# A change to a kernel

A Trainium2 kernel in Tile for eight cores. Each change is traced through the code before it is run; then its result is given, and at the end why.

## The inputs

From the reference program:

~~~python
kernel_name = 'mk_adj_resnorm_d2_adj_r2_b83687'
~~~

The reference program's inputs, by name, type and shape, before any split over the cores:

~~~text
x: bfloat16 [16, 512, 128]
adj: bfloat16 [16, 512, 512]
L0_gnn_w_se: bfloat16 [3, 128]
L0_gnn_b_se: bfloat16 [3]
L0_gnn_conv1_w: bfloat16 [128, 128, 1]
L0_gnn_bn1_g: bfloat16 [128]
L0_gnn_bn1_b: bfloat16 [128]
L0_gnn_bn1_m: bfloat16 [128]
L0_gnn_bn1_v: bfloat16 [128]
L0_gnn_conv2_w: bfloat16 [128, 128, 17]
L0_gnn_bn2_g: bfloat16 [128]
L0_gnn_bn2_b: bfloat16 [128]
L0_gnn_bn2_m: bfloat16 [128]
L0_gnn_bn2_v: bfloat16 [128]
L0_gnn_w_msg: bfloat16 [128, 128]
L0_gnn_b_msg: bfloat16 [128]
L0_gnn_w_ih: bfloat16 [384, 256]
L0_gnn_b_ih: bfloat16 [384]
L0_gnn_w_hh: bfloat16 [384, 128]
L0_gnn_b_hh: bfloat16 [384]
L1_gnn_W: bfloat16 [128, 128]
L1_gnn_bW: bfloat16 [128]
L1_gnn_wai: bfloat16 [1, 128]
L1_gnn_bai: bfloat16 [1]
L1_gnn_waj: bfloat16 [1, 128]
L1_gnn_baj: bfloat16 [1]
~~~

## The kernel

This version passes the check below. Parts that the changes do not touch are left out, as marked.

~~~python
import concourse.tile as tile
from concourse import bass, mybir
from concourse.libnrt import ArmIdentity, fabric_of
AF = mybir.ActivationFunctionType
OP = mybir.AluOpType
ET = mybir.EngineType
BF = mybir.dt.bfloat16
I16 = mybir.dt.int16
F32 = mybir.dt.float32
F32R = mybir.dt.float32r
ALL = ("core_a", "core_b", "hbm")
NB, N, D, TAPS, PAD = 2, 512, 128, 17, 8
MASK_NEG, SINK_NEG = -9000000000000000.0, -1000000000.0
def input_shard_spec():
    return {"x": (ALL, None, None), "adj": (ALL, None, None)}
class Bank:
    def __init__(self, shape, dt, name):
        self.shape, self.dt, self.name = shape, dt, name
        self.users, self.ap, self.spare = 0, None, 0
class Step:
    def __init__(self, ways, reads, writes, bias, lag):
        self.tilt, self.hold, self.pick = 0, 0, -1
        self.ways, self.reads, self.writes, self.bias, self.lag = ways, reads, writes, bias, lag
        self.eng, self.cost, self.fn = ways[0]
        self.deps, self.succ = {}, []
        self.banks = [k for k in reads if isinstance(k, Bank)]
class Plan:
    LAT = {("PE", "PE"): 0, ("V", "V"): 127, ("A", "A"): 142, ("G", "G"): 98, ("G", "V"): 80, ("V", "G"): 190, ("V", "A"): 128,
           ("A", "V"): 152, ("A", "G"): 70, ("V", "PE"): 150, ("A", "PE"): 155}
    def __init__(self):
        self.steps, self.seen_w, self.seen_r, self.bias = [], {}, {}, 0
    def add(self, ways, reads=(), writes=(), lag=0):
        s = Step(ways, list(reads), list(writes), self.bias, lag)
        for k in s.reads:
            for w in self.seen_w.get(k, ()):
                s.deps[w] = True
        for k in s.writes:
            for r in self.seen_r.get(k, ()):
                s.deps[r] = True
            if isinstance(k, Bank):
                for w in self.seen_w.get(k, ()):
                    s.deps[w] = True
        for k in s.reads:
            self.seen_r.setdefault(k, []).append(s)
        for k in s.writes:
            if isinstance(k, Bank):
                self.seen_w[k] = [s]
                self.seen_r[k] = []
            else:
                self.seen_w.setdefault(k, []).append(s)
        for k in set(s.reads + s.writes):
            if isinstance(k, Bank):
                k.users += 1
        s.deps.pop(s, None)
        self.steps.append(s)
        return s
    def lat(self, a, b):
        return a.lag + self.LAT.get((a, b), 200 if a == "PE" else 170 if b == "PE" else 140)
    def order(self, arrivals, engine_free):
# ... lines 60 to 62 left out
        for s in steps:
            for d in s.deps:
                d.succ.append(s)
        for s in reversed(steps):
            s.rank = s.cost + max([s.lag + self.LAT.get((s.eng, t.eng), 150) + t.rank for t in s.succ], default=0)
        for s in steps:
            s.prio = s.rank + s.bias + s.tilt
            s.at = {}
            s.base = max([arrivals[k] for k in s.reads if k in arrivals], default=0)
            s.left = len(s.deps)
        left = {}
        for s in steps:
# ... lines 75 to 80 left out
        while todo:
            best = None
            for s in todo:
                need = [k for k in s.writes if isinstance(k, Bank) and k not in where]
                t0 = 0
                if need:
                    ok = [b for b in banks if b is not None]
                    if len(ok) <= max(k.spare for k in need):
                        continue
                    t0 = min(ok)
# ... lines 91 to 104 left out
            for k in need:
                i = min((b, i) for i, b in enumerate(banks) if b is not None)[1]
                banks[i] = None
                where[k] = i
                got.append((k, i))
            cost = w[1]
            if w[0] == "PE":
                tick = int((t + 1906) // 3413)
                cost *= 1.0 if ticks.get(tick - 1, 0) > 1570 else 1.62
                ticks[tick] = ticks.get(tick, 0) + w[1]
            end = t + cost
            free_at[w[0]] = end
            for k in s.banks:
                if k not in reader or reader[k][1] < end:
                    reader[k] = (w[0], end)
            end_all = max(end_all, end)
            out.append((s, w, t, got))
            todo.remove(s)
            for u in s.succ:
                for x in u.ways:
                    u.at[x[0]] = max(u.at.get(x[0], 0), end + s.lag + self.LAT.get((w[0], x[0]), 200 if w[0] == "PE" else 170 if x[0] == "PE" else 140))
                u.left -= 1
                if not u.left:
                    todo.append(u)
            for k in set(s.reads + s.writes):
                if isinstance(k, Bank):
                    left[k] -= 1
                    if not left[k]:
                        banks[where[k]] = end + 190
        assert len(out) == len(steps), "unplaced steps"
        return end_all, out
    def emit(self, order, alloc):
        for s, w, t, got in order:
            for k, i in got:
                k.ap = alloc(k, i)
            w[2]()
GH = "nmpT{}"
YH = "n{}"
GATE = (0, 0)
ONE_S = (1, 1)
ADD_M = (1, 1)
HALF = (1, 1)
ON_PE = (0, 1)
BIAS_Z = (0, 1)
SPLIT_Y = (0, 0)
TILT = [-337581, -337276, -336942, -336727, -346323, 163507, 165270, -191582, -257468, 136563, -296200, -248383, -245364, 141762, 90701, -241780, 38065, -258928, -133567, -242518, 108645, -217129, -409568, -250980, 58225, -245752, 113279, -245461, -267462, -244611, 49675, 35879, 82890, -131455, 54009, -122335, 41415, -312615, -12620, 71016, -255029, -7385, -208715, -220903, -330220, -200974, -324340, 118919, -322824, 98004, 101321, -204847, -342796, -321209, -388820, -298309, -348964, -240482, 1137, -165731, 55694, -222337, 70068, -263341, -149955, -247092, -350144, -219097, -286912, -348598, -156011, -353443, -246340, -286864, -248594, 92687, 110288, 114419, 24794, 36759, 36121, -250639, -291370, 4951, -396174, -133609, -118934, 25007, 80048, -166633, -130087, -385232, 105487, 34565, -307254, -3224, -138243, -230135, -238904, -125142, -140343, -364674, -247501, 78861, -174979, -234347, -7104, -233959, -268867, 86607, 6037, -35964, 111504, -320193, 101803, -237908, -322375, -321188, -233282, 25948, -4790, 7897, -129155, -155250, -113172, -218293, 1007, -151578, 113228, -24418, 91976, 109164, -121392, -267954, -267861, 7951, -266638, -160198, -150256, -313358, -160707, 115690, 116311, -240619, 113100, -24189, -134347, -296541, -154427, -119314, -403098, -292644, -291718, 135697, 107610, 6701, -285652, -114389, -359536, -292346, -323602, -161115, 42550, -213493, -220815, 116460, -119964, -174549, -353001, 106135, 99407, 47435, -2601, 22293, -180610, 9264, 35418, 109222, 91256, 6083, -360386, 124035, 56318, -211065, -359396, -291769, -163238, -160319, -163556, 93106, -207149, -361000, 121803, -306569, -157577, 155491, 110207, -310877, -455826, -229779, -454314, -40823, -277231, -198046, -107232, -210029, -204986, -14091, 175036, 66216, -249579, 176804, -16591, -246356, -246263, -369913, -191536, -253796, -141183, -237832, -292406, -153021, -138872, -242131, 82424, -91243, -259872, 113873, -25609, 104224, -238037, -279833, -279504, -389927, -423053, -295559, -413638, -259025, 17864, -313073, -153969, -237794, -388188, 81620, -319626, -279599, -416412, -232215, -254749, -179205, 52501, -247412, -99443, -234779, 48109, -333440, 144323, -316018, 161049, -280979, -315691, -315110, -402522, -254946, -234101, -205105, -224581, -184668, 25036, -162662, -299574, -286818, -203899, 174010, 130104, -168778, 35080, 348, -324344, -328105, 2450, -92179, 35166, -109033, -321777, -135479, -140573, 166456, -432658, -255727, 137525, 89197, -252604, -210988, -231658, 60823, 56669, -295170, 121701, -96534, -102588, 2182, -4842, 112701, 138048, 73659, 26442, 126465, 127388, -256748, 101637, -275439, -141604, -154202, -153916, 40392, -149292, -158891, -4052, -251109, 15618, -309730, -252619, 3185, 11655, -376366, -2946, -159107, 13148, -306556, -267286, -158095, 127243, -144245, 110281, -290507, -6972, 110482, -250248, -374184, -203391, -248480, 106121, -199443, 100531, 24286, -63481, -364756, -298961, -63995, -274640, -256843, -136039, -119084, 22568, -11475, 108916, -236671, 11446, -167302, -111724, -419348, -421639, 12861, -253481, -165668, -157892, 101315, -11978, -262065, 67308, -239171, -253797, -11812, 77552, -220014, -247080, -325622, 6564, 48864, -246338, 19838, -96311, 83400, -296342, -237977, -231924, -429541, -236835, 14759, -419257, -171961, -212988, -108216, -83041, -169077, -173568, -177972, -238293, -225789, -262771, -266017, -300597, 140255, -195113, 155842, 46718, 50712, -311317, -162617, 47155, 146801, -326467, 30172, -397877, -391502, 31750, -260157, -151646, 52515, -241210, -321721, -277816, -249635, 47634, -273777, 28969, 37409, 44740, -279664, 99015, -275258, -146006, -300737, -243520, -396940, -345845, 134232, -270288, -240460, 78077, 48739, -200473, 135185, -379624, -267679, 44908, 208532, 50672, 45241, -256651, 54752, -344624, 38113, 49834, -250683, 102569, -268039, 6519, -168031, 104307, -19051, -310394, -148592, -127763, -311012]
HOLD = [-29, 197, -283, 0, 0, 376, 1166, 633, 0, 392, 546, 1250, 596, 69, 121, 243, 127, 0, 880, -780, 0, -336, 233, 0, 270, 227, 0, 0, 821, 313, 0, 0, 0, -61, 0, 0, 0, 576, 0, 0, 581, 433, 0, 173, 0, 0, 0, 461, 6, 308, 0, 0, 394, -247, 240, -97, 466, 0, -273, 0, 0, -67, 2251, -176, 486, 108, 50, 63, -185, 251, 301, 0, 456, 149, -143, 97, 594, 830, 0, 0, 0, 938, 0, 16, 78, 585, -182, 0, 479, 590, 0, 931, 514, 0, 591, -205, 94, -202, 0, 0, 87, 741, 933, 563, -38, -101, -197, -30, -263, -23, 23, 0, -100, -211, -1382, 0, 0, -72, -173, -85, -550, -75, 1618, 0, 0, 0, 43, 187, -52, 6, 44, 109, 0, -258, 174, 38, 32, 23, 177, -1500, 0, 0, -180, -83, -146, -154, 57, 0, -43, -238, 0, -644, -121, -84, 625, -1105, -1161, 65, 509, -393, 425, 265, 0, 254, 0, 0, -263, 0, 0, 231, 270, 0, 84, 357, 627, 318, 354, -1500, -1500, -1342, 851, -567, 141, -227, 342, -683, 0, 0, 404, 0, -71, 0, 52, 401, 208, 253, 203, 0, 427, 411, 442, 441, 880, 929, 1236, 266, 366, 518, 0, 1402, -1500, 18, 985, 528, 808, 547, 79, -1486, -177, -194, 0, -1158, 60, -522, -118, 376, -501, 0, -44, 135, 398, 489, 0, 457, 0, 0, 360, -125, -381, 1278, 0, -28, 265, 1198, 56, 423, 570, 0, 0, 0, 0, 286, -275, 441, 0, -18, 213, 0, 73, 0, 0, 0, -274, 1095, -344, -265, 380, 0, 339, 1366, 181, 451, 352, 300, -278, 944, 0, -546, 370, 969, -374, -564, 13, -207, -75, 508, 542, 547, 1707, 58, 0, 732, 933, -250, 381, -98, -198, -230, 47, 0, 30, 0, 0, 51, 320, -368, 376, 328, 0, 386, 0, 0, 347, 952, 901, 0, -338, 943, 869, 176, 0, 357, -322, 0, -272, 23, -342, -135, 718, 771, 401, 0, 0, 263, 486, 0, -217, 502, 1289, 1254, 0, 170, 387, 0, 0, 338, -399, -330, 169, 474, -556, 91, 281, 524, -164, 11, 476, 51, -394, 28, -254, 471, 608, -425, 219, -922, 19, 454, 262, 0, 0, -269, -320, 0, 587, 456, -1500, 0, 0, 876, 216, 46, -135, -303, 264, 0, -1500, -192, -271, 490, 321, -180, 415, -320, 253, 0, 0, 0, 0, 0, 0, 0, 498, 970, 898, -379, 510, 213, 556, 172, 463, 345, 0, 105, 378, 0, 833, -329, 0, 915, 133, -334, 0, 502, 7, 258, 0, 398, 127, -365, -1500, 0, 0, 0, 0, -183, -70, 1411, 1142, 364, 308, 0, 1, 727, 0, 397, 69, 330, 734, -380, 410, -1307, -1474, 49, -1092, 0, 98, 0, -20, 0, 0, 0, 1859, 1918, 1377, 1823]
PICK = [-1, -1, -1, -1, 0, 1, -1, -1, -1, 0, -1, -1, -1, -1, -1, 1, -1, -1, -1, -1, -1, -1, -1, -1, -1, -1, -1, -1, -1, -1, -1, 0, -1, 0, -1, 1, -1, -1, -1, -1, -1, -1, -1, -1, -1, -1, -1, -1, -1, 1, -1, 0, -1, -1, 1, -1, -1, -1, -1, -1, -1, -1, -1, -1, -1, 1, 1, -1, -1, 1, -1, -1, -1, -1, -1, -1, 0, -1, -1, -1, 0, -1, -1, -1, -1, -1, -1, -1, -1, -1, -1, -1, -1, -1, -1, -1, -1, -1, -1, -1, -1, 1, -1, -1, 0, -1, -1, -1, -1, -1, -1, -1, -1, -1, -1, -1, -1, -1, -1, -1, -1, -1, 0, -1, -1, 1, 1, -1, -1, -1, -1, -1, -1, -1, -1, -1, -1, -1, -1, -1, -1, -1, -1, -1, -1, -1, -1, -1, -1, 0, -1, -1, -1, -1, -1, -1, -1, -1, -1, -1, -1, 0, 1, -1, -1, -1, -1, -1, 1, -1, -1, -1, -1, -1, 0, -1, 1, -1, -1, -1, -1, -1, -1, -1, -1, -1, -1, -1, -1, -1, -1, -1, -1, -1, -1, -1, -1, -1, -1, -1, 1, -1, 0, -1, -1, 0, 0, -1, -1, 1, -1, -1, -1, -1, -1, -1, -1, 0, 1, -1, -1, 0, 1, -1, -1, -1, 0, -1, -1, 0, -1, -1, -1, -1, 0, -1, 0, -1, 1, 1, 0, -1, -1, -1, -1, -1, -1, -1, -1, -1, -1, 0, -1, -1, -1, -1, 0, -1, -1, -1, 1, -1, -1, -1, -1, -1, 1, -1, -1, -1, 1, -1, -1, -1, -1, -1, -1, -1, -1, -1, -1, -1, -1, -1, -1, -1, -1, -1, -1, -1, -1, -1, -1, -1, 0, -1, -1, -1, -1, -1, -1, -1, -1, -1, -1, -1, -1, -1, -1, -1, -1, -1, -1, -1, -1, 1, 1, 0, -1, -1, -1, -1, -1, -1, -1, -1, -1, -1, 1, -1, -1, -1, -1, -1, -1, -1, -1, -1, -1, 1, 0, -1, -1, -1, -1, -1, -1, -1, -1, -1, -1, 0, 0, -1, -1, -1, -1, -1, 1, -1, -1, -1, -1, -1, -1, -1, -1, -1, -1, -1, -1, -1, -1, -1, -1, -1, -1, 1, 1, -1, -1, -1, -1, -1, -1, -1, -1, -1, -1, -1, 1, -1, 1, 1, 1, 0, 1, -1, -1, 1, -1, -1, -1, -1, -1, 1, 0, -1, -1, -1, -1, -1, 2, -1, -1, -1, -1, -1, -1, 0, -1, -1, -1, -1, -1, -1, -1, 0, -1, 0, -1, 0, 0, -1, -1, -1, -1, -1, -1, -1, -1, -1, -1, -1, -1, -1, -1, -1, 0, -1, -1, -1, -1, -1, -1, 0, -1, 1, -1, -1, -1, -1, -1, -1, -1, -1]
GATHERS = [[(0, 4)], [(0, 2), (2, 4)]]
def kernel(tc, ins, outs):
    nc = tc.nc
    V, S, T, G = nc.vector, nc.scalar, nc.tensor, nc.gpsimd
    out = outs[0]
    PIECES = 3
    with tc.sbuf_pool(name="const", bufs=1) as cp, tc.psum_pool(name="banks", bufs=1) as pp:
        def const(shape, dt, name):
            return cp.tile(shape, dt, name=name)
        land = const([128, 8, NB, 512], BF, "land")
        with tc.collective(replica_groups=[list(range(8))], shared_outs=[land[:]], sems=PIECES) as cc, \
                tc.manual_schedule():
            body(tc, nc, V, S, T, G, ins, out, const, pp, land, cc)
def body(tc, nc, V, S, T, G, ins, out, const, pp, land, cc):
    idle = const([128, 512], BF, "idle")
    V.memset(idle[:], 0.0)
    ident = const([128, 128], BF, "ident")
    ones = const([128, 128], BF, "ones")
    V.memset(ones[:], 1.0)
    G.affine_select(out=ident[:], in_=ones[:], compare_op=OP.is_equal, fill=0.0, base=0,
                    pattern=[[-1, 128]], channel_multiplier=1)
    xN = const([128, NB, 4, D], BF, "xN")
    wse = const([3, D], BF, "wse")
    vB = const([4, D], BF, "vB")
    vD = const([4, D], BF, "vD")
    vC = const([9, D], BF, "vC")
    c1N = const([128, D], BF, "c1N")
    c2N = const([128, D * TAPS], BF, "c2N")
    adjN = const([128, NB, 4, N], BF, "adjN")
    wihN = const([128, 3, 2 * D], BF, "wihN")
    whhN = const([128, 3, D], BF, "whhN")
    wmN = const([128, D], BF, "wmN")
    WN = const([128, D], BF, "WN")
    bmrow = const([128, D], BF, "bmrow")
    bab = const([128, 2], BF, "bab")
    V.memset(bmrow[:], 0.0)
    V.memset(bab[:], 0.0)
    ld = nc.sync.dma_start
    bnv = ["bn1_v", "bn2_v", "bn1_g", "bn2_g", "bn1_m", "bn2_m", "bn1_b", "bn2_b"]
    def tokens(src):
        return src.rearrange("(h p k) d -> p h k d", h=2, k=2)
    def tiles(dst):
        return dst.rearrange("p (h k) d -> p h k d", h=2)
    def row(q, t, i, name):
        q(out=t[i:i + 1, :], in_=ins["L0_gnn_" + name][None, :])
    ld(out=tiles(xN[:, 0]), in_=tokens(ins["x"][0]))
    ld(out=wse[:], in_=ins["L0_gnn_w_se"][:, :])
    ld(out=tiles(xN[:, 1]), in_=tokens(ins["x"][1]))
# ... lines 201 to 230 left out
    R = [const([96, 512], F32R, f"R{b}") for b in range(NB)]
    L = [const([96, 512], F32R, f"L{b}") for b in range(NB)]
# ... lines 233 to 241 left out
    def dcost(n, x=1.0):
        return 65 + n / 0.96 / x
    def acost(n, aps=0, sb=0):
        return (93 if sb else 51) + 0.833 * n + 93 * aps
    def dve(n, fn, r, w, x=1.0):
        plan.add([("V", dcost(n, x), fn)], r, w)
    def act(n, fn, r, w, aps=0, sb=0):
        plan.add([("A", acost(n, aps, sb), fn)], r, w)
    def pool(cost, fn, r, w, lag=0):
        plan.add([("G", cost, fn)], r, w, lag)
    def pe(n, fn, r, w):
        plan.add([("PE", 0.514 * n, fn)], r, w)
    def evac(n, dst, src, r, w, x=1.0):
        plan.add([("V", dcost(n, x), lambda: V.tensor_copy(dst, src())), ("A", acost(n), lambda: S.copy(dst, src()))], r, w)
    def either(n, fn, r, w, x=1.0):
        plan.add([("V", dcost(n, x), lambda: fn(V)), ("G", (2.2 if x > 1 else 2.4) * n + 30, lambda: fn(G))], r, w)
    def mm(bank, sub, lhsT, rhs, start, stop, n, r):
        pe(n, lambda: T.matmul(sub(bank.ap), lhsT=lhsT, rhs=rhs, start=start, stop=stop, skip_group_check=True),
           r, [bank])
    def load_vc():
        for k, (dst, src) in enumerate(((vC[0:3, :], ins["L0_gnn_b_ih"].rearrange("(g p) -> g p", p=128)),
                                        (vC[3:6, :], ins["L0_gnn_b_hh"].rearrange("(g p) -> g p", p=128)),
                                        (vC[6:7, :], ins["L1_gnn_wai"][:, :]), (vC[7:8, :], ins["L1_gnn_waj"][:, :]),
                                        (vC[8:9, :], ins["L1_gnn_bW"][None, :]), (bab[0:1, 0:1], ins["L1_gnn_bai"][None, :]),
                                        (bab[0:1, 1:2], ins["L1_gnn_baj"][None, :]))):
            pool(500, lambda dst=dst, src=src: G.dma_start(out=dst, in_=src), [], ["vC" if k < 5 else "bab"], 2000)
    def stay_warm():
        for k in range(4):
            p = Bank([128, 512], F32, f"warm{k}")
            p.spare = 2
            mm(p, whole, idle[:, 0:128], idle[:], True, True, 512, ["warm"])
    def warm_up():
        p = Bank([128, 512], F32, "warmps")
        for k in range(4):
            mm(p, whole, idle[:, 0:128], idle[:], True, True, 512, [])
# ... lines 277 to 280 left out
    def tposes(bank, srcs, r, n=128, k=128):
        def go():
            for i, s in enumerate(srcs):
                T.transpose(bank.ap[:, i] if len(srcs) > 1 else bank.ap[:], s, ident[0:k, 0:k])
        pe(n * len(srcs), go, r, [bank])
    def x_front(b):
        p = Bank([128, 4, 128], BF, f"xTp{b}")
        tposes(p, [xN[:, b, j] for j in range(4)], [f"x{b}"])
        evac(512, xT[b][:], lambda: p.ap[:].rearrange("p j q -> p (j q)"), [p], [f"xT{b}"], 2)
    def wse_prep():
        p = Bank([128, 3], BF, "wsep")
        tposes(p, [wse[:]], ["wse"], 3, 3)
        dve(9, lambda: V.tensor_copy(Wrep[:].rearrange("c (k w) -> c k w", w=32)[:, :, 0:3],
                                     p.ap[:].unsqueeze(1).broadcast_to([128, 3, 3])), [p], ["Wrep"])
# ... lines 295 to 307 left out
    def wm_prep():
        p = Bank([128, 128], BF, "wmp")
        tposes(p, [wmN[:]], ["wm"])
        evac(128, wmT[:], lambda: p.ap[:], [p], ["wmT"], 2)
    bmb = const([128, 128], BF, "bmb")
    def bm_prep():
        p = Bank([128, 128], F32, "bmp")
        mm(p, whole, ones[:], bmrow[:], True, True, 128, ["bm"])
        evac(128, bmb[:], lambda: p.ap[:], [p], ["bmb"])
    def message(b):
        p = Bank([128, 4, 128], F32, f"msgp{b}")
        def go():
            if not ADD_M[b]:
                T.matmul(p.ap[:], lhsT=ones[:], rhs=bmrow[:].unsqueeze(1).broadcast_to([128, 4, 128]),
                         start=True, stop=False, skip_group_check=True)
            for j in range(4):
                T.matmul(p.ap[:, j], lhsT=xT[b][:, 128 * j:128 * j + 128], rhs=wmT[:], start=(ADD_M[b] and j == 0),
                         stop=(j == 3), skip_group_check=True)
# ... lines 326 to 343 left out
                def go(i=i, pa=pa, h=h):
                    for j in range(4):
                        T.transpose(pa.ap[:, i, j], adjN[:, b, j].rearrange("p (h q k) -> p h k q", h=2, k=2)[:, h, i],
                                    ident[:])
# ... lines 348 to 390 left out
            def go(p=pw, k0=k0, kn=kn):
                for k in range(kn):
                    T.matmul(p.ap[:, k], lhsT=c2v[:, k0 + k], rhs=dg2[:], start=(k == 0), stop=True,
                             skip_group_check=True)
# ... lines 395 to 400 left out
    PARTS = [[(0, 256), (256, 512)] if HALF[b] else [(0, 512)] for b in range(NB)]
    def conv(b):
# ... lines 403 to 417 left out
        ue, to = [const([128, 256], F32, f"{nm}{b}") for nm in ("ue", "to")]
# ... lines 419 to 426 left out
        either(256, lambda o: o.tensor_tensor(hp(ve[:]), xk[:, 0], hp(ue[:]), OP.add), [f"ue{b}", f"xT{b}"], [f"ve{b}"])
        every = [f"xcT{b}{t}" for t in range(len(PARTS[b]))]
        plan.add([("V", dcost(256, 4) + 63, lambda: V.tensor_scalar(ck[:, 0], hp(ve[:]), bi[:, 1:2], 0.0, OP.add, OP.max)),
                  ("A", acost(256, 1, 1), lambda: S.activation(ck[:, 0], hp(ve[:]), AF.Relu, bias=bi[:, 1:2]))],
                 [f"ve{b}", "bi"], every)
        for t, (lo, hi) in enumerate(PARTS[b]):
            conv_part(b, t, lo // 2, hi // 2, mix, t2, vo, ck)
    def conv_part(b, t, lo, hi, mix, t2, vo, ck):
        n = hi - lo
        q = Bank([128, n], F32, f"cs{b}{t}")
        for a in range(9):
            lhsT, key = (wsum[:, a], "wsum") if a < 8 else (w2T[:, 16], "w2T4")
            mm(q, whole, lhsT, mix[:, a + lo:a + hi], a == 0, a == 8, n, [key, f"mix{b}"])
        dve(n + 64, lambda: V.scalar_tensor_tensor(vo[:, lo:hi], q.ap[:], bi[:, 1:2], t2[:, lo:hi], OP.add, OP.add),
            [q, "bi", f"t2{b}"], [f"vo{b}{t}"])
        dst = ck[:, 1, lo // 128:hi // 128]
        src = vo[:, lo:hi].rearrange("d (h p) -> d h p", p=128)
        plan.add([("V", dcost(n, 4), lambda: V.tensor_scalar(dst, src, 0.0, None, OP.max)),
                  ("A", acost(n, 0, 1), lambda: S.activation(dst, src, AF.Relu))], [f"vo{b}{t}"], [f"xcT{b}{t}"])
    wihT = const([128, 2, 3, 128], BF, "wihT")
    whhT = const([128, 3, 128], BF, "whhT")
    WT = const([128, 128], BF, "WT")
# ... lines 449 to 491 left out
        def go():
            T.matmul(p3.ap[:, 0:128], lhsT=bWrep[:], rhs=cen[:], start=True, stop=True, skip_group_check=True)
            T.matmul(p3.ap[:, 128:130], lhsT=bWrep[:], rhs=cb[:, 6:8], start=False, stop=False, skip_group_check=True)
            T.matmul(p3.ap[:, 128:130], lhsT=ones[:], rhs=bab[:], start=False, stop=True, skip_group_check=True)
# ... lines 496 to 502 left out
    SQ = float(D) ** 0.5
    def gru(b):
        tiles_ = [const([128, 512], BF, f"{nm}{b}") for nm in ("tr", "tz", "q", "zm", "w", "n", "e", "wq", "x3")]
        x3 = tiles_[-1]
        plan.add([("V", dcost(512, 4), lambda: V.tensor_scalar(x3[:], xT[b][:], 3.0, None, OP.mult)),
                  ("G", 1452, lambda: G.tensor_scalar(x3[:], xT[b][:], 3.0, None, OP.mult))], [f"xT{b}"], [f"x3{b}"])
        for t, (lo, hi) in enumerate(PARTS[b]):
            gru_part(b, t, lo, hi, *tiles_)
    def gru_part(b, u, lo, hi, tr, tz, q, zm, w, n, e, w0, x3):
        c, N_, B = slice(lo, hi), hi - lo, f"{b}{u}"
        for dst, name, g in ((tr, "r", 0), (tz, "z", 1)):
            p = Bank([128, N_], F32, f"{name}{B}")
# ... lines 515 to 529 left out
            def wpool():
                G.tensor_tensor(w0[:, c], tz[:, c], xT[b][:, c], OP.mult)
                G.tensor_tensor(w[:, c], w0[:, c], x3[:, c], OP.add)
# ... lines 533 to 548 left out
        for h in range(lo // 256, hi // 256):
            K = f"{b}{h}"
            py = Bank([128, 2, 129], F32, f"y{K}")
            for k, (src, key, wt) in enumerate(terms):
                def go(src=src, wt=wt, k=k, py=py, h=h):
                    for i in range(2):
                        c0 = 256 * h + 128 * i
                        T.matmul(py.ap[:, i, 0:128], lhsT=src[:, c0:c0 + 128], rhs=wt[:], start=(i == 0 and k == 0),
                                 stop=(k == len(terms) - 1), skip_group_check=True)
                    if not k:
                        T.matmul(py.ap[:, :, 128], lhsT=ones[:], rhs=root[:], start=False, stop=True,
                                 skip_group_check=True)
                pe(256 if k else 300, go, [key, "cen", "cenm", YH.format(B)] if k < len(terms) - 1 else [key], [py])
            ss, r = [const([128, 2], F32, f"{nm}{K}") for nm in ("ss", "rb")]
            for i in range(2):
# ... lines 564 to 567 left out
            def onact(h=h, r=r, py=py):
                for i in range(2):
                    S.activation(x1[b][:, 2 * h + i], py.ap[:, i, 0:128], AF.Copy, scale=r[:, i:i + 1])
# ... lines 571 to 577 left out
    negm = [const([128, 4, N], BF, f"negm{b}") for b in range(NB)]
    yo = [land[:, 0, b].rearrange("p (j d) -> p j d", j=4) for b in range(NB)]
    def mask(b):
        for j in range(4):
            plan.add([("G", 1880, lambda j=j: G.tensor_scalar(negm[b][:, j], adjN[:, b, j], 0.0, MASK_NEG, OP.is_le, OP.mult)),
                      ("V", dcost(512, 4), lambda j=j: V.tensor_scalar(negm[b][:, j], adjN[:, b, j], 0.0, MASK_NEG,
                                                                       OP.is_le, OP.mult))], [f"adj{b}"], [f"ng{b}{j}"])
    def attn(b):
        vjx, vix, cx, kj, ki, kc = vj8, vi8, C8, "vj8", "vi8", "C8"
        X1T = [f"x1T{b}0", f"x1T{b}1"]
        def natural(sub, lhsT, r, start, stop):
            for h in range(2):
                mm(sub, lambda ap, h=h: ap[:, 256 * h:256 * h + 256], lhsT,
                   x1T[b][:, 256 * h:256 * h + 256].rearrange("d (k p) -> d p k", k=2), start and not h, stop, 256,
                   r + ([f"x1T{b}{h}"] if start else X1T))
# ... lines 593 to 602 left out
        def go():
            for j in range(4):
                T.matmul(pai.ap[:, j:j + 1], lhsT=x1T[b][:, 128 * j:128 * j + 128], rhs=vix[:], start=(j == 0),
                         stop=(j == 3), skip_group_check=True)
# ... lines 607 to 611 left out
            def goz(pz=pz, h=h):
                for j in range(2):
                    c0 = 256 * h + 128 * j
                    T.matmul(pz.ap[:, j], lhsT=x1T[b][:, c0:c0 + 128], rhs=WT[:], start=(j == 0),
                             stop=(j == 1), skip_group_check=True)
                if BIAS_Z[b]:
                    T.matmul(pz.ap[:], lhsT=share[:], rhs=bWb[:].unsqueeze(1).broadcast_to([128, 2, 128]), start=False,
                             stop=True, skip_group_check=True)
# ... lines 620 to 626 left out
        for h in range(2):
            K = f"{b}{h}"
# ... lines 629 to 658 left out
                def gop(pr=sk[:, i, 0:512], pt=pt, i=i):
                    for jm in range(4):
                        T.transpose(pt.ap[:, i, jm], pr.rearrange("p (h q k) -> p h k q", h=2, k=2)[:, jm // 2, jm % 2], ident[:])
# ... lines 662 to 664 left out
                def gov(pT=pT, po=po, i=i):
                    for jm in range(4):
                        T.matmul(po.ap[:, i], lhsT=pT[:, jm], rhs=zS[b][:, jm], start=(i == 0 and jm == 0),
                                 stop=(jm == 3), skip_group_check=True)
                pe(516, gov, [f"pT{K}{i}", f"zS{b}"], [po])
            dve(8, lambda den=den, po=po, sk=sk: V.tensor_tensor(den[:], po.ap[:, :, 128], sk[:, :, 512], OP.add),
                [po, f"pr{K}0", f"pr{K}1"], [f"den{K}"])
            dve(8, lambda den=den, y=y: V.tensor_scalar(y[:, :, 128], den[:], (1e-5 * D) ** 0.5, None, OP.mult),
                [f"den{K}"], [f"dd{K}"])
            if SPLIT_Y[b]:
                dx = const([128, 2, 128], F32, f"dx{K}")
                either(256, lambda o, dx=dx, den=den, h=h: o.tensor_tensor(
                    dx[:], x1[b][:, 2 * h:2 * h + 2], den[:].unsqueeze(2).broadcast_to([128, 2, 128]), OP.mult),
                    [f"den{K}", f"x1{K}"], [f"dx{K}"])
                dve(256, lambda y=y, dx=dx, po=po: V.tensor_tensor(y[:, :, 0:128], po.ap[:, :, 0:128], dx[:], OP.add),
                    [po, f"dx{K}"], [f"y2{K}0", f"y2{K}1"])
            for i in range(2):
                j = 2 * h + i
                if not SPLIT_Y[b]:
                    dve(190, lambda y=y, i=i, j=j, po=po, den=den: V.scalar_tensor_tensor(
                        y[:, i, 0:128], x1[b][:, j], den[:, i:i + 1], po.ap[:, i, 0:128], OP.mult, OP.add),
                        [po, f"den{K}", f"x1{K}"], [f"y2{K}{i}"])
                junk = const([128, 129], F32, f"junkb{K}{i}")
                plan.add([("A", acost(129, 1, 1), lambda y=y, i=i, ss=ss, junk=junk: S.activation(
                               junk[:], y[:, i], AF.Square, scale=1 / SQ, accum_out=ss[:, i:i + 1])),
                          ("V", dcost(137), lambda y=y, i=i, ss=ss, junk=junk: V.tensor_tensor_reduce(
                               junk[:], y[:, i], y[:, i], scale=1.0 / D, scalar=0.0, op0=OP.mult, op1=OP.add,
                               accum_out=ss[:, i:i + 1]))], [f"y2{K}{i}", f"dd{K}"], [f"ss2{K}"])
            pool(664, lambda ss=ss, rb=rb: G.tensor_tensor(rb[:], ss[:], nhalf[:, 0:2], OP.pow), [f"ss2{K}"], [f"rrb{K}"])
            def yact(y=y, rb=rb, h=h):
                for i in range(2):
                    S.activation(yo[b][:, 2 * h + i], y[:, i, 0:128], AF.Copy, scale=rb[:, i:i + 1])
            plan.add([(e, c, lambda y=y, rb=rb, h=h, o=o: o.tensor_tensor(
                yo[b][:, 2 * h:2 * h + 2], y[:, :, 0:128], rb[:].unsqueeze(2).broadcast_to([128, 2, 128]), OP.mult))
                for e, c, o in (("V", 337, V), ("G", 570, G))] + [("A", 2 * acost(128, 1, 1), yact)],
                [f"rrb{K}", f"y2{K}0", f"y2{K}1"], [f"yo{K}"])
        for n, (lo, hi) in enumerate(GATHERS[b]):
            pool(400, lambda n=n, lo=lo, hi=hi: gather(b, lo, hi, n + sum(len(g) for g in GATHERS[:b])),
                 [f"yo{b}{h}" for h in range(2) if lo <= 2 * h < hi], [f"sent{b}{n}"], 2500)
            plan.add([("Q", 637 * (hi - lo), lambda: None)], [f"sent{b}{n}"], [f"stored{b}{n}"])
    def gather(b, lo, hi, piece):
        src = yo[b][:, lo:hi].rearrange("p j d -> p (j d)")
        lnd = land[:, :, b, D * lo:D * hi]
        dst = out.rearrange("(r b) (h p k) d -> b h p r (k d)", b=NB, h=2, k=2)[b]
        fab = fabric_of("TRN2")
        everyone = [ArmIdentity(k, n=128) for k in range(128)]
        by_logical = {a.logical: a for a in everyone}
        sem = cc.sems[piece]
        for arm in tc.SwitchCoreId(engines=[ET.Pool, ET.SP], n=128):
            rank = arm.logical % 8
            base = arm.logical - rank
            r0 = by_logical[base].pa
            mask = lambda a: fab.get_dma_mask(a.pa.rid, int(a.pa.se_id), r0.rid, int(r0.se_id))
            if rank:
                cc.remote_dma(lnd[:, rank], src, remote_sem=sem, pid=r0.pnc,
                              routing_id=r0.rid, dma_engine_mask=mask(arm))
            else:
                inc = sum(bin(mask(by_logical[base + r])).count("1") for r in range(1, 8))
                for h in range(lo // 2, hi // 2):
                    nc.sync.dma_start(out=dst[h][:, 0], in_=land[:, 0, b, 256 * h:256 * h + 256])
                cc.wait_entry_barrier(synchronizes=[])
                cc.wait_inc(sem, inc, acquire=[lnd[:, 1:]])
                for h in range(lo // 2, hi // 2):
                    nc.sync.dma_start(out=dst[h][:, 1:], in_=land[:, 1:, b, 256 * h:256 * h + 256])
    warm_up()
    plan.bias = -20000
    plan.add([("V", 541, lambda: V.memset(R[1][32:64].bitcast(F32), -1.0)),
              ("G", 600, lambda: G.memset(R[1][32:64].bitcast(F32), -1.0))], [], ["RL1"])
    plan.add([("V", 541, lambda: V.memset(L[1][0:32].bitcast(F32), -1.0)),
              ("G", 600, lambda: G.memset(L[1][0:32].bitcast(F32), -1.0))], [], ["RL1"])
    for o, src, x, op, r, w in ((cen, ident, -1.0 / 128, OP.add, [], "cen"), (cenm, cen, -1.0, OP.mult, ["cen"], "cenm")):
        plan.add([("V", 103, lambda o=o, src=src, x=x, op=op: V.tensor_scalar(o[:], src[:], x, None, op)),
                  ("G", 420, lambda o=o, src=src, x=x, op=op: G.tensor_scalar(o[:], src[:], x, None, op))], r, [w])
    plan.bias = 30000
    for b in range(NB):
        x_front(b)
    wse_prep()
    wm_prep()
    if any(ADD_M):
        bm_prep()
    conv_prep()
    load_vc()
    gate_prep()
    attn_prep()
    for b in range(NB):
        plan.bias = 30000 * (1 - b)
        sim(b)
        message(b)
        nmp(b)
        conv(b)
        gru(b)
        plan.bias = 0 * (1 - b)
        mask(b)
        attn(b)
    plan.bias = -90000
    stay_warm()
    arrivals = dict(x0=2400, wse=2400, x1=3150, adj0=4750, vB=4780, c1=4980, c2=6750, wm=6950, bm=6950, wih=7550, whh=8100, adj1=9650, W=9850, warm=2400, vD=6800, vC=9900)
    engine_free = dict(V=2050, A=1500, G=4150, PE=550, Q=0)
    for s, t, h, k in zip(plan.steps, TILT, HOLD, PICK):
        s.tilt, s.hold, s.pick = t, h, k
    plan.arrv, plan.efv = arrivals, engine_free
    best = plan.order(arrivals, engine_free)
    plan.emit(best[1], lambda k, i: pp.tile(k.shape, k.dt, name=k.name, tag=f"bank{i}"))
    return best
~~~

## The check

Each version is built for the chip and then run in the instruction-level simulator with its race detector on. The run must end, and the outputs must be finite and agree with the reference within bounds. A version can fail by a data race, a semaphore race, a deadlock, NaN or inf, wrong values, a read of memory that it has not written, or a refusal by the build. The simulator fills memory that was never written with NaN and refuses most reads of bytes that still belong to an earlier tile. Tile gives a tile its slot at its first write; tiles of one tag take their slots in the order in which the code first writes them, while other ready work may be reordered; a deadlock over slots is found when the kernel is built.

## Change 1, to the kernel above

~~~diff
--- before.py
+++ after.py
@@ -147,20 +147,20 @@
 ON_PE = (0, 1)
 BIAS_Z = (0, 1)
 SPLIT_Y = (0, 0)
-TILT = [-337581, -337276, -336942, -336727, -346323, 163507, 165270, -191582, -257468, 136563, -296200, -248383, -245364, 141762, 90701, -241780, 38065, -258928, -133567, -242518, 108645, -217129, -409568, -250980, 58225, -245752, 113279, -245461, -267462, -244611, 49675, 35879, 82890, -131455, 54009, -122335, 41415, -312615, -12620, 71016, -255029, -7385, -208715, -220903, -330220, -200974, -324340, 118919, -322824, 98004, 101321, -204847, -342796, -321209, -388820, -298309, -348964, -240482, 1137, -165731, 55694, -222337, 70068, -263341, -149955, -247092, -350144, -219097, -286912, -348598, -156011, -353443, -246340, -286864, -248594, 92687, 110288, 114419, 24794, 36759, 36121, -250639, -291370, 4951, -396174, -133609, -118934, 25007, 80048, -166633, -130087, -385232, 105487, 34565, -307254, -3224, -138243, -230135, -238904, -125142, -140343, -364674, -247501, 78861, -174979, -234347, -7104, -233959, -268867, 86607, 6037, -35964, 111504, -320193, 101803, -237908, -322375, -321188, -233282, 25948, -4790, 7897, -129155, -155250, -113172, -218293, 1007, -151578, 113228, -24418, 91976, 109164, -121392, -267954, -267861, 7951, -266638, -160198, -150256, -313358, -160707, 115690, 116311, -240619, 113100, -24189, -134347, -296541, -154427, -119314, -403098, -292644, -291718, 135697, 107610, 6701, -285652, -114389, -359536, -292346, -323602, -161115, 42550, -213493, -220815, 116460, -119964, -174549, -353001, 106135, 99407, 47435, -2601, 22293, -180610, 9264, 35418, 109222, 91256, 6083, -360386, 124035, 56318, -211065, -359396, -291769, -163238, -160319, -163556, 93106, -207149, -361000, 121803, -306569, -157577, 155491, 110207, -310877, -455826, -229779, -454314, -40823, -277231, -198046, -107232, -210029, -204986, -14091, 175036, 66216, -249579, 176804, -16591, -246356, -246263, -369913, -191536, -253796, -141183, -237832, -292406, -153021, -138872, -242131, 82424, -91243, -259872, 113873, -25609, 104224, -238037, -279833, -279504, -389927, -423053, -295559, -413638, -259025, 17864, -313073, -153969, -237794, -388188, 81620, -319626, -279599, -416412, -232215, -254749, -179205, 52501, -247412, -99443, -234779, 48109, -333440, 144323, -316018, 161049, -280979, -315691, -315110, -402522, -254946, -234101, -205105, -224581, -184668, 25036, -162662, -299574, -286818, -203899, 174010, 130104, -168778, 35080, 348, -324344, -328105, 2450, -92179, 35166, -109033, -321777, -135479, -140573, 166456, -432658, -255727, 137525, 89197, -252604, -210988, -231658, 60823, 56669, -295170, 121701, -96534, -102588, 2182, -4842, 112701, 138048, 73659, 26442, 126465, 127388, -256748, 101637, -275439, -141604, -154202, -153916, 40392, -149292, -158891, -4052, -251109, 15618, -309730, -252619, 3185, 11655, -376366, -2946, -159107, 13148, -306556, -267286, -158095, 127243, -144245, 110281, -290507, -6972, 110482, -250248, -374184, -203391, -248480, 106121, -199443, 100531, 24286, -63481, -364756, -298961, -63995, -274640, -256843, -136039, -119084, 22568, -11475, 108916, -236671, 11446, -167302, -111724, -419348, -421639, 12861, -253481, -165668, -157892, 101315, -11978, -262065, 67308, -239171, -253797, -11812, 77552, -220014, -247080, -325622, 6564, 48864, -246338, 19838, -96311, 83400, -296342, -237977, -231924, -429541, -236835, 14759, -419257, -171961, -212988, -108216, -83041, -169077, -173568, -177972, -238293, -225789, -262771, -266017, -300597, 140255, -195113, 155842, 46718, 50712, -311317, -162617, 47155, 146801, -326467, 30172, -397877, -391502, 31750, -260157, -151646, 52515, -241210, -321721, -277816, -249635, 47634, -273777, 28969, 37409, 44740, -279664, 99015, -275258, -146006, -300737, -243520, -396940, -345845, 134232, -270288, -240460, 78077, 48739, -200473, 135185, -379624, -267679, 44908, 208532, 50672, 45241, -256651, 54752, -344624, 38113, 49834, -250683, 102569, -268039, 6519, -168031, 104307, -19051, -310394, -148592, -127763, -311012]
-HOLD = [-29, 197, -283, 0, 0, 376, 1166, 633, 0, 392, 546, 1250, 596, 69, 121, 243, 127, 0, 880, -780, 0, -336, 233, 0, 270, 227, 0, 0, 821, 313, 0, 0, 0, -61, 0, 0, 0, 576, 0, 0, 581, 433, 0, 173, 0, 0, 0, 461, 6, 308, 0, 0, 394, -247, 240, -97, 466, 0, -273, 0, 0, -67, 2251, -176, 486, 108, 50, 63, -185, 251, 301, 0, 456, 149, -143, 97, 594, 830, 0, 0, 0, 938, 0, 16, 78, 585, -182, 0, 479, 590, 0, 931, 514, 0, 591, -205, 94, -202, 0, 0, 87, 741, 933, 563, -38, -101, -197, -30, -263, -23, 23, 0, -100, -211, -1382, 0, 0, -72, -173, -85, -550, -75, 1618, 0, 0, 0, 43, 187, -52, 6, 44, 109, 0, -258, 174, 38, 32, 23, 177, -1500, 0, 0, -180, -83, -146, -154, 57, 0, -43, -238, 0, -644, -121, -84, 625, -1105, -1161, 65, 509, -393, 425, 265, 0, 254, 0, 0, -263, 0, 0, 231, 270, 0, 84, 357, 627, 318, 354, -1500, -1500, -1342, 851, -567, 141, -227, 342, -683, 0, 0, 404, 0, -71, 0, 52, 401, 208, 253, 203, 0, 427, 411, 442, 441, 880, 929, 1236, 266, 366, 518, 0, 1402, -1500, 18, 985, 528, 808, 547, 79, -1486, -177, -194, 0, -1158, 60, -522, -118, 376, -501, 0, -44, 135, 398, 489, 0, 457, 0, 0, 360, -125, -381, 1278, 0, -28, 265, 1198, 56, 423, 570, 0, 0, 0, 0, 286, -275, 441, 0, -18, 213, 0, 73, 0, 0, 0, -274, 1095, -344, -265, 380, 0, 339, 1366, 181, 451, 352, 300, -278, 944, 0, -546, 370, 969, -374, -564, 13, -207, -75, 508, 542, 547, 1707, 58, 0, 732, 933, -250, 381, -98, -198, -230, 47, 0, 30, 0, 0, 51, 320, -368, 376, 328, 0, 386, 0, 0, 347, 952, 901, 0, -338, 943, 869, 176, 0, 357, -322, 0, -272, 23, -342, -135, 718, 771, 401, 0, 0, 263, 486, 0, -217, 502, 1289, 1254, 0, 170, 387, 0, 0, 338, -399, -330, 169, 474, -556, 91, 281, 524, -164, 11, 476, 51, -394, 28, -254, 471, 608, -425, 219, -922, 19, 454, 262, 0, 0, -269, -320, 0, 587, 456, -1500, 0, 0, 876, 216, 46, -135, -303, 264, 0, -1500, -192, -271, 490, 321, -180, 415, -320, 253, 0, 0, 0, 0, 0, 0, 0, 498, 970, 898, -379, 510, 213, 556, 172, 463, 345, 0, 105, 378, 0, 833, -329, 0, 915, 133, -334, 0, 502, 7, 258, 0, 398, 127, -365, -1500, 0, 0, 0, 0, -183, -70, 1411, 1142, 364, 308, 0, 1, 727, 0, 397, 69, 330, 734, -380, 410, -1307, -1474, 49, -1092, 0, 98, 0, -20, 0, 0, 0, 1859, 1918, 1377, 1823]
-PICK = [-1, -1, -1, -1, 0, 1, -1, -1, -1, 0, -1, -1, -1, -1, -1, 1, -1, -1, -1, -1, -1, -1, -1, -1, -1, -1, -1, -1, -1, -1, -1, 0, -1, 0, -1, 1, -1, -1, -1, -1, -1, -1, -1, -1, -1, -1, -1, -1, -1, 1, -1, 0, -1, -1, 1, -1, -1, -1, -1, -1, -1, -1, -1, -1, -1, 1, 1, -1, -1, 1, -1, -1, -1, -1, -1, -1, 0, -1, -1, -1, 0, -1, -1, -1, -1, -1, -1, -1, -1, -1, -1, -1, -1, -1, -1, -1, -1, -1, -1, -1, -1, 1, -1, -1, 0, -1, -1, -1, -1, -1, -1, -1, -1, -1, -1, -1, -1, -1, -1, -1, -1, -1, 0, -1, -1, 1, 1, -1, -1, -1, -1, -1, -1, -1, -1, -1, -1, -1, -1, -1, -1, -1, -1, -1, -1, -1, -1, -1, -1, 0, -1, -1, -1, -1, -1, -1, -1, -1, -1, -1, -1, 0, 1, -1, -1, -1, -1, -1, 1, -1, -1, -1, -1, -1, 0, -1, 1, -1, -1, -1, -1, -1, -1, -1, -1, -1, -1, -1, -1, -1, -1, -1, -1, -1, -1, -1, -1, -1, -1, -1, 1, -1, 0, -1, -1, 0, 0, -1, -1, 1, -1, -1, -1, -1, -1, -1, -1, 0, 1, -1, -1, 0, 1, -1, -1, -1, 0, -1, -1, 0, -1, -1, -1, -1, 0, -1, 0, -1, 1, 1, 0, -1, -1, -1, -1, -1, -1, -1, -1, -1, -1, 0, -1, -1, -1, -1, 0, -1, -1, -1, 1, -1, -1, -1, -1, -1, 1, -1, -1, -1, 1, -1, -1, -1, -1, -1, -1, -1, -1, -1, -1, -1, -1, -1, -1, -1, -1, -1, -1, -1, -1, -1, -1, -1, 0, -1, -1, -1, -1, -1, -1, -1, -1, -1, -1, -1, -1, -1, -1, -1, -1, -1, -1, -1, -1, 1, 1, 0, -1, -1, -1, -1, -1, -1, -1, -1, -1, -1, 1, -1, -1, -1, -1, -1, -1, -1, -1, -1, -1, 1, 0, -1, -1, -1, -1, -1, -1, -1, -1, -1, -1, 0, 0, -1, -1, -1, -1, -1, 1, -1, -1, -1, -1, -1, -1, -1, -1, -1, -1, -1, -1, -1, -1, -1, -1, -1, -1, 1, 1, -1, -1, -1, -1, -1, -1, -1, -1, -1, -1, -1, 1, -1, 1, 1, 1, 0, 1, -1, -1, 1, -1, -1, -1, -1, -1, 1, 0, -1, -1, -1, -1, -1, 2, -1, -1, -1, -1, -1, -1, 0, -1, -1, -1, -1, -1, -1, -1, 0, -1, 0, -1, 0, 0, -1, -1, -1, -1, -1, -1, -1, -1, -1, -1, -1, -1, -1, -1, -1, 0, -1, -1, -1, -1, -1, -1, 0, -1, 1, -1, -1, -1, -1, -1, -1, -1, -1]
-GATHERS = [[(0, 4)], [(0, 2), (2, 4)]]
+TILT = [238251, 238579, 767972, 661070, 694934, 553851, 612187, 608256, 193334, 557079, 190911, 224678, 88343, 557315, 703310, 217568, 693206, 635018, 846810, 575004, 556629, 634520, 680816, 580270, 705788, 571911, 579500, 746376, 676322, 551605, 694467, 216830, 688925, 558888, 690686, 200571, 696912, 230332, 691797, 146487, 683791, 488872, 734687, 736636, 660981, 636988, 642881, 495502, 693794, 178717, 694596, 87169, 41002, 690964, 476520, 690127, 251251, 217652, 514125, 483839, 460871, 580867, 79450, 735684, 203327, 264469, 253815, 81115, 756018, 655943, 205543, 213202, 495093, 868693, 222599, 344470, 614635, 206153, 695008, 577040, 69717, 722822, 704397, 702143, 73139, 698415, 679674, 684537, 222219, 581178, 824383, 685071, 864542, 695547, 219984, 56885, 681448, 692701, 238896, 85982, 635703, 586513, 702955, 65038, 729345, 692215, 681114, 687151, 688764, 691635, 683424, 845562, 675293, 689544, 696040, 688220, 686516, 851032, 693290, 692540, 683521, 846266, 69795, 257051, 195732, 487961, 635885, 532780, 684161, 677537, 842967, 647030, 677541, 649443, 677891, 689617, 636249, 573274, 478303, 681927, 249302, 681921, 680856, 647317, 649525, 852811, 650698, 640245, 95138, 194097, 554649, 690340, 650403, 170930, 640785, 735082, 638266, 634577, 641869, 651017, 259233, 561693, 586190, 633883, 658052, 691871, 165476, 648049, 186372, 175681, 607240, 731242, 638746, 104396, 548446, 73208, 72440, 690969, 651839, 626487, 659368, 247957, 731546, 168400, 717960, 728602, 578516, 579632, 190554, 168311, 850567, 168651, 629242, 725389, 580396, 753028, 640028, 644604, 644662, 103770, 62610, 199369, 645732, 584281, 86818, 778480, 249709, 194843, 473299, 90939, 97799, 51727, 229578, 156059, 736920, 644241, 104195, 263239, 597032, 107732, 235216, 697468, 599696, 734642, 250799, 400842, 494124, 76682, 489686, 750025, 195783, 465679, 154141, 463449, 78593, 152743, 78464, 540845, 107037, 98199, 98177, 74684, 249755, 73375, 354210, 73795, 698447, 160766, 79772, 484724, 217481, 744896, 402962, 214457, 492948, 112425, 501529, 444592, 240522, 541029, 107030, 103447, 390211, 0, 0, 736320, 690191, 264870, 611134, 243113, 556624, 224948, 226097, 486381, 97631, 192055, 674418, 625750, 107564, 759654, 283705, 91133, 225570, 714316, 720044, 718106, 731452, 293591, 623933, 190330, 662958, 221791, 481278, 689861, 874648, 130260, 518755, 719102, 874185, 777787, 719399, 666440, 761185, 758765, 142884, 639609, 489633, 487070, 317474, 212065, 827264, 316810, 50681, 98868, 90490, 360913, 233849, 476818, 137574, 91258, 645285, 51867, 825441, 641906, 218603, 668382, 202531, 51419, 319733, 92922, 69412, 477178, 625594, 358357, 37227, 61134, 121630, 625954, 456459, 213797, 69108, 69577, 596342, 122299, 397390, 720236, 692254, 215347, 175646, 389074, 692995, 358192, 192480, 60055, 586351, 335725, 622289, 624675, 205919, 693538, 96005, 837698, 67907, 243848, 262194, 819618, 236237, 255134, 252513, 154175, 461579, 732884, 692177, 366259, 218037, 362416, 693260, 786600, 775418, 777936, 591378, 733835, 622429, 99097, 644115, 229829, 198452, 135187, 477856, 697615, 238764, 819761, 148944, 211996, 196616, 78059, 616919, 136180, 603138, 538953, 783212, 475263, 862853, 730242, 666746, 246306, 417294, 71686, 482635, 764397, 759400, 463415, 621674, 69827, 88971, 203974, 863104, 697460, 621056, 460298, 546635, 251115, 124100, 570644, 478561, 156658, 202511, 717318, 718444, 66827, 76183, 700998, 542515, 701491, 96512, 470783, 193620, 74862, 463469, 244113, 69587, 720084, 646307, 860379, 621000, 249554, 420926, 485764, 162563, 216289, 625650, 125882, 626632, 106093, 103537, 73820, 626050, 196825, 542524, 543227, 84731, 388863, 543740, 391720, 636762, 614379, 448931, 784556]
+HOLD = [0, 199, -37, 0, -339, 610, 0, -22, -340, 552, 0, 93, 6, -374, 0, 172, 0, 0, 274, -327, 0, -243, 44, -358, 0, 0, -207, 84, 0, 4, 0, -346, -8, 0, 30, -343, 79, 427, 142, 87, -87, 254, 327, 413, 352, 0, 0, 0, -60, 0, 149, 0, 0, 173, 46, -6, 0, 0, -350, -84, 0, 511, -1500, -1500, -20, 96, -185, 461, 22, 0, 194, -93, 0, 0, -51, 0, 455, -52, 71, -40, 0, 562, 273, -11, 325, 371, 327, 0, 0, 0, 42, 78, 521, 77, 402, 0, -176, 160, -349, 95, 104, 409, 401, -1500, 504, 29, 687, 84, 0, 0, 142, 0, -71, 164, 0, 0, 0, -355, -29, 100, 0, -150, -292, 0, 0, 211, 0, 0, -246, -250, -453, -97, -51, 0, 98, -43, 0, 0, 0, -820, -323, -457, 91, -239, 0, 71, 0, -323, 0, -57, -57, -1500, -178, 0, 815, -1452, -889, -588, 0, -1500, 0, 193, 0, -1401, -266, -422, -257, 0, -366, 269, 53, 0, 0, -190, 0, -18, 502, -1500, -430, -250, 187, -1500, -89, -158, 355, -1500, 288, -300, -77, -1500, -327, -54, -548, 81, 0, 0, 53, -446, -227, 0, -109, -3, 223, 0, 467, 186, 0, -305, 0, 1267, -19, 235, 1120, -175, 337, 0, 354, 1212, 399, 185, -257, 64, -284, 0, -36, 366, 207, 0, 0, 484, 356, 152, -379, 75, 989, -189, 107, 380, -240, 0, 0, -43, 582, 192, 70, -282, 253, -225, -135, 372, 299, 417, 0, 0, 216, 0, 324, 103, 390, -47, 0, 0, 0, 0, 0, 0, 287, 0, 0, 57, 360, -237, 0, 381, -2, -248, 269, 1125, 201, -331, 562, 1168, 0, 13, 186, -1158, -281, -126, 351, -175, 0, 0, -242, 1133, 385, 432, 65, 209, -311, 0, -232, 74, 369, -102, 357, 304, 377, 253, 0, 0, -34, 243, 0, -475, -243, 0, 0, -250, 0, 864, 462, -164, 0, 380, 15, 0, -68, 0, -286, 1369, 1011, 558, 330, -273, 0, -133, 0, 171, 0, -161, 0, -112, 422, -259, 0, -262, 213, 0, 0, 0, -273, -373, 0, 0, 171, 0, 526, 353, 204, -57, 133, 427, 0, -118, -514, 357, 0, -310, 281, 0, -176, -224, -223, 200, -241, 0, -79, -12, -23, 334, 0, 475, 0, 0, -140, -715, 0, 38, 59, -97, 437, -832, 0, 0, 0, 0, 0, -30, 7, 168, -71, 113, -4, -34, 536, 711, 583, -990, 59, 279, 216, 2, 534, 350, 0, 0, 330, 571, 592, 552, 490, 0, 0, 0, 140, 0, 135, -62, 0, 594, 202, 59, 0, -295, 0, 0, -393, -289, -77, 1070, 1467, 193, 0, 0, -387, 475, 297, 454, 448, 514, 156, 0, 0, -431, -288, 85, -656, -289, 598, 228, 0, 435, 97, 0, 244, 805, 582, 596]
+PICK = [-1, -1, -1, -1, 1, 1, -1, 0, -1, -1, -1, 1, -1, -1, -1, 1, -1, 0, -1, -1, -1, -1, -1, -1, -1, -1, -1, -1, -1, 0, -1, 1, -1, 0, -1, 1, -1, 0, -1, 1, -1, -1, -1, -1, -1, -1, -1, -1, -1, 0, -1, -1, -1, -1, 1, -1, -1, -1, -1, -1, -1, -1, 0, -1, -1, 0, -1, -1, -1, 1, -1, -1, -1, -1, -1, -1, -1, 1, -1, -1, 1, -1, -1, -1, -1, -1, -1, -1, -1, -1, -1, -1, -1, -1, -1, -1, -1, -1, -1, -1, -1, 1, -1, -1, 1, -1, -1, -1, -1, -1, -1, -1, -1, -1, -1, -1, -1, -1, -1, -1, -1, -1, -1, -1, -1, 1, -1, -1, -1, -1, -1, -1, -1, -1, -1, -1, -1, -1, -1, -1, -1, -1, -1, -1, -1, -1, -1, -1, -1, 0, 0, -1, -1, -1, -1, -1, -1, -1, -1, -1, -1, -1, -1, -1, -1, -1, -1, -1, 0, -1, -1, -1, -1, -1, 0, -1, 1, -1, -1, -1, -1, -1, -1, -1, -1, -1, -1, 0, 0, -1, -1, -1, -1, -1, -1, -1, -1, -1, -1, -1, 0, -1, -1, -1, 1, 0, 1, -1, -1, -1, 0, -1, -1, -1, -1, -1, -1, -1, 1, -1, -1, 1, 1, -1, -1, -1, 0, -1, -1, 1, -1, -1, -1, -1, -1, -1, 0, -1, 1, -1, 0, -1, -1, 0, -1, -1, -1, -1, -1, -1, -1, 0, -1, -1, -1, -1, -1, -1, 0, -1, 1, -1, -1, -1, -1, -1, -1, -1, -1, -1, -1, -1, 1, -1, -1, -1, -1, -1, -1, -1, -1, -1, -1, -1, -1, -1, -1, -1, -1, -1, -1, -1, -1, 1, -1, -1, 1, -1, -1, -1, -1, -1, -1, -1, -1, -1, -1, -1, -1, -1, -1, -1, -1, -1, 1, -1, -1, 1, 1, 0, -1, -1, -1, -1, -1, -1, -1, -1, -1, -1, -1, -1, -1, -1, -1, -1, -1, -1, -1, -1, -1, 0, -1, -1, -1, -1, -1, -1, -1, -1, -1, -1, -1, 0, 1, -1, -1, -1, -1, -1, -1, -1, -1, -1, -1, -1, 1, -1, 1, -1, -1, -1, -1, -1, -1, -1, -1, -1, -1, -1, 1, -1, -1, -1, -1, -1, -1, -1, -1, -1, -1, -1, 0, -1, -1, 1, -1, 0, -1, -1, -1, 1, -1, -1, -1, -1, -1, 1, 0, -1, -1, -1, -1, -1, 2, -1, -1, -1, -1, -1, -1, 0, -1, -1, -1, -1, -1, -1, -1, 1, -1, 1, -1, -1, -1, -1, -1, -1, -1, -1, -1, -1, -1, -1, -1, -1, -1, 0, -1, -1, -1, -1, -1, -1, -1, 0, -1, 1, -1, 1, -1, -1, -1, -1, -1, -1, -1, -1]
+GATHERS = [[(0, 2), (2, 4)], [(0, 2), (2, 4)]]
 def kernel(tc, ins, outs):
     nc = tc.nc
     V, S, T, G = nc.vector, nc.scalar, nc.tensor, nc.gpsimd
     out = outs[0]
-    PIECES = 3
+    PIECES = 4
     with tc.sbuf_pool(name="const", bufs=1) as cp, tc.psum_pool(name="banks", bufs=1) as pp:
         def const(shape, dt, name):
             return cp.tile(shape, dt, name=name)
         land = const([128, 8, NB, 512], BF, "land")
-        with tc.collective(replica_groups=[list(range(8))], shared_outs=[land[:]], sems=PIECES) as cc, \
+        with tc.collective(replica_groups=[list(range(8))], shared_outs=[land[:]], sems=2 * PIECES) as cc, \
                 tc.manual_schedule():
             body(tc, nc, V, S, T, G, ins, out, const, pp, land, cc)
 def body(tc, nc, V, S, T, G, ins, out, const, pp, land, cc):
@@ -700,8 +700,9 @@
                 [f"rrb{K}", f"y2{K}0", f"y2{K}1"], [f"yo{K}"])
         for n, (lo, hi) in enumerate(GATHERS[b]):
             pool(400, lambda n=n, lo=lo, hi=hi: gather(b, lo, hi, n + sum(len(g) for g in GATHERS[:b])),
-                 [f"yo{b}{h}" for h in range(2) if lo <= 2 * h < hi], [f"sent{b}{n}"], 2500)
+                 [f"yo{b}{h}" for h in range(2) if lo <= 2 * h < hi], [f"sent{b}{n}"], 2600)
             plan.add([("Q", 637 * (hi - lo), lambda: None)], [f"sent{b}{n}"], [f"stored{b}{n}"])
+    sent = {}
     def gather(b, lo, hi, piece):
         src = yo[b][:, lo:hi].rearrange("p j d -> p (j d)")
         lnd = land[:, :, b, D * lo:D * hi]
@@ -716,8 +717,12 @@
             r0 = by_logical[base].pa
             mask = lambda a: fab.get_dma_mask(a.pa.rid, int(a.pa.se_id), r0.rid, int(r0.se_id))
             if rank:
-                cc.remote_dma(lnd[:, rank], src, remote_sem=sem, pid=r0.pnc,
+                cc.remote_dma(lnd[:, rank], src, remote_sem=sem, local_sem=cc.sems[4 + piece], pid=r0.pnc,
                               routing_id=r0.rid, dma_engine_mask=mask(arm))
+                sent.setdefault(rank, []).append((cc.sems[4 + piece], bin(mask(arm)).count("1"), src))
+                if len(sent[rank]) == 4:
+                    for done, n, read in sent[rank]:
+                        cc.wait_inc(done, n, acquire_for_writing=[read], block_collective=True)
             else:
                 inc = sum(bin(mask(by_logical[base + r])).count("1") for r in range(1, 8))
                 for h in range(lo // 2, hi // 2):
~~~

### Trace

1. Diff hunks in order.
 - `TILT`, `HOLD`, `PICK`: new numbers. They touch step order, way choice and the moments at which PSUM banks are assigned.
 - `GATHERS`: batch 0 goes from one piece `(0, 4)` to `(0, 2), (2, 4)`. This touches `land`, `yo`, `out` slices and the piece numbers.
 - `PIECES` 3 to 4, `sems=2 * PIECES`: eight collective semaphores instead of three.
 - Gather lag 2500 to 2600: planner cost only.
 - `sent = {}`: a Python dictionary shared by all calls of `gather`.
 - `remote_dma` gains `local_sem=cc.sems[4 + piece]`. New `sent` bookkeeping follows, with waits issued when a list reaches length four.

2. Can the new numbers break a dependency? `order` takes a step only from `todo`, and a successor enters when `if not u.left: todo.append(u)` with `s.left = len(s.deps)`. `deps` comes from `add`, which does not read the three lists. The printed assignment `s.tilt, s.hold, s.pick = t, h, k` changes priority, hold and way. The lines using `hold` and `pick` are partly left out in `order`, so their exact effect stays unseen.

3. Can the new order hand out a PSUM bank too early? A bank is taken with `banks[i] = None` and returned only when `left[k]` reaches zero, that is, after every step that names it. `emit` calls `pp.tile(..., tag=f"bank{i}")` in the same placed order, so all uses of one holder are emitted before the next holder of that tag. The assertion `len(out) == len(steps)` catches a plan with unplaced steps. No slot cycle appears in the printed part.

4. Does `PICK` match the steps? Splitting batch 0 adds one `pool` gather step and one `"Q"` step, two entries more. `zip` stops at the shortest list, and a step left over keeps `tilt, hold, pick = 0, 0, -1`. The only three-way step printed is the `yo` step, and `PICK` holds a single 2. The chosen indices cannot all be checked against the left-out builders.

5. Pieces and slices. The number is `n + sum(len(g) for g in GATHERS[:b])`: batch 0 gives 0 and 1, batch 1 gives 2 and 3. Receive semaphores are `cc.sems[0..3]` and local ones `cc.sems[4..7]`; `sems` is 8, so no index is out of range.
 For batch 0, piece 0, `src` is `yo[0][:, 0:2]` and `lnd` is columns `0:256`; h runs over 0. For piece 1, columns are `256:512` and h is 1. The `out` halves are disjoint. The reads list `yo{b}{h}` for `lo <= 2 * h < hi` gives `yo00`, then `yo01`, so each piece follows the writer of its own half.

6. Rank 0 receive count. `inc` sums the mask bits of ranks 1 to 7 once per piece, each piece on its own semaphore. Each sender issues one `remote_dma` per piece with the same mask function. The count matches, and `acquire=[lnd[:, 1:]]` covers the read in the following `dma_start`. All cores run one emitted order, so four pieces give no new crossed wait.

7. Now the local semaphores. The intended picture is four sends per core, then four waits on semaphores 4, 5, 6 and 7. The key is `rank`, while the loop is `for arm in tc.SwitchCoreId(engines=[ET.Pool, ET.SP], n=128)` with `rank = arm.logical % 8`. Does one call of `gather` append once per rank, or more often?
 The body reads `by_logical[base]` out of 128 identities, so arms carry logical numbers 0 to 127, and each rank occurs in sixteen of them.

8. By hand, for the first emitted call, say piece 0, rank 1:
 - logical 1: `sent[1]` has length 1, no wait.
 - logical 9: length 2, no wait. Logical 17: length 3, no wait.
 - logical 25: length 4. The loop emits four waits, but every entry was appended in this same piece, so all four name `cc.sems[4]`, each with its own arm's mask count, and `src` of piece 0.
 - logical 33: length 5; no later arm has length 4.
 By logical 121 the length is 16. The second call starts at 17, and the last call ends at 64. The test `== 4` never holds again.
 The same holds for ranks 2 to 7: their only waits sit in arms 26 to 31.

9. What does each core then execute? Cores whose arm is 1 to 7 issue four `remote_dma` with `local_sem` set to semaphores 4 to 7 and execute no `wait_inc` on any of them. So four semaphores receive completion increments that nothing on the core awaits, and the `acquire_for_writing` and `block_collective=True` intended for the end are absent there. Cores in arms 25 to 31 would wait four times on one semaphore that a single send raises, which could only be met if `wait_inc` did not count cumulatively.

10. Which of these arms does the check run? The kernel is for eight cores with `replica_groups=[list(range(8))]`, so logical 0 to 7 is the natural set. There the fault is the missing wait and not the fourfold one. A hang would need arms 25 to 31 to run, or the builder to trace their counts.

11. Is an unawaited completion harmless? The Trainium skill, in its DMA page, says that completion semaphores are raised by the participating engines as each one's data lands, and that only the full count shows the transfer has finished. Issue of the `remote_dma` on Pool therefore orders nothing after it. Any reset of `cc.sems[4..7]` when the collective closes has no wait behind it on cores 1 to 7. In the earlier version no user-named local semaphore existed, so this increment is new. How the collective closes is not printed. If it drains its own transfers, the increments are ordered after all.

12. Data side of the same point. `src` is `land[:, 0, b]` through `yo`. After a piece is sent, no printed line writes those columns again, since each `yo{b}{h}` step writes its own half once. No value changes under a pending send, so wrong values and a local memory race do not follow.

13. Space: no new tile is made, and `land` keeps its shape. The added operands are semaphore handles and an access pattern of an existing tile.

14. Weighing. The arithmetic of pieces, slices and receive counts closes. The one fault met for certain is that `sent` mixes arms of equal rank, so the cores under check raise four local semaphores without a wait. The likeliest report is an increment unordered with the clear at the end. A hang from the fourfold wait or a builder refusal comes next, and a pass is possible if the close of the collective covers the sends itself.

Verdict before the run: it fails with a semaphore race (chance of passing: 35 in 100).

### Result

The version failed with a semaphore race.

~~~text
concourse.bass_interp.WorkerRaceCondition: Worker process crashed during simulation: 3 (exit code 1), 5 (exit code 1)
Worker 3 raised bass_rust.SemaphoreRace: Pool (I-4935) clears semaphore 105:collective_4_88 from 16 to 0 but is not ordered after these increments of it, which may then land after it:
Pool (I-1226) (incremented it to 16)
(The other workers' errors are in this exception's `raised`, and on stderr.)
~~~

## Trying a fix

Steps 7 to 9 and 11 hold: on worker 3, Pool I-1226 brings semaphore 105, likely `cc.sems[4]`, to 16, and I-4935 clears it unordered. Keying `sent` by `arm.logical` gives every sending arm one entry and one wait per piece.

~~~diff
--- before.py
+++ after.py
@@ -720,7 +720,7 @@
                 cc.remote_dma(lnd[:, rank], src, remote_sem=sem, local_sem=cc.sems[4 + piece], pid=r0.pnc,
                               routing_id=r0.rid, dma_engine_mask=mask(arm))
-                sent.setdefault(rank, []).append((cc.sems[4 + piece], bin(mask(arm)).count("1"), src))
-                if len(sent[rank]) == 4:
-                    for done, n, read in sent[rank]:
+                sent.setdefault(arm.logical, []).append((cc.sems[4 + piece], bin(mask(arm)).count("1"), src))
+                if len(sent[arm.logical]) == 4:
+                    for done, n, read in sent[arm.logical]:
                         cc.wait_inc(done, n, acquire_for_writing=[read], block_collective=True)
             else:
~~~

Each arm's list now reaches four at its own last send, so semaphores 4 to 7 each get one Pool wait in that arm before any clear. All four sends precede the waits, so no wait blocks a later send. The open point is the count: if a send adds 16 to `local_sem` whatever its mask, a smaller bit count would leave increments unordered. The matching remote count makes the mask count likelier. Chance of passing: 70 in 100.

The patched version passed the check.

The run bears out the key in the simulator, not on a chip, and shows that the mask count agrees with what these sends raise. It does not tell a rule of one increment per mask bit from a fixed 16: the message shows one instruction bringing the semaphore to 16, and the masks are not printed. It does not confirm "likely `cc.sems[4]`": a guess, since the order of the calls is not printed. The patch cures the fault and keeps all of the change. Each sending arm's Pool now waits after its fourth send for all four of its sends. No other printed place needs mending.

## Why change 1 failed

The deciding rule is that a Pool clear must be ordered after every earlier increment of the semaphore, and that, of the counts on a collective's semaphores, only announced ones are waited for at the end of a Tile kernel. A `local_sem` that no `wait_inc` announces and no other wait covers has nothing to order it. Before the change these sends named no `local_sem`, and that version passed. On a chip, by the message, an increment may land after the clear, which would leave its count in the semaphore.

The trace in hindsight. The verdict was right. Step 7 decided it by asking whether the key `rank` is appended to more than once in one call; step 8 ran it out, and recounts correctly if the switch yields its arms in logical order, which is not printed; in any order a list reaches four within the first call. Steps 9 and 14 count four unawaited semaphores; if piece 0 is emitted first, as step 8 supposes, three, `cc.sems[5]` to `cc.sems[7]`, are announced by no arm, while `cc.sems[4]` is announced in arms 25 to 31 (in the same arm order) and the join pads the others, so its state is open. Step 10 guessed which logical cores run; step 2 rested partly on left-out `order` lines. The failing run settles step 11's doubt: the close of the collective does not cover an unannounced `local_sem`. The patched version's pass bears out the key as the fault.

To carry over. When a send gains a `local_sem` and its waits are gathered in a Python container inside a loop over arms, check that the key is unique per arm, so that each arm which sends also declares a wait for every semaphore it raises.
